# A change to a kernel

A Trainium2 kernel in Tile. Each change is traced through the code before it is run; then its result is given, and at the end why.

## The inputs

From the reference program:

~~~python
kernel_name = 'mk_gnn_preln_d1_gnn_r8_fca230'
_drawn_inputs = setup_inputs
def setup_inputs(seed: int=0):
    np.random.seed(seed)
    _w = jnp.asarray
    def _rec_inputs():
        import jax
        import jax.numpy as jnp
        _gk = jax.random.key(seed)
        x = -0.000202 + 1 * jax.random.normal(jax.random.fold_in(_gk, 1), (6250, 64), jnp.float32)
        _s = jax.random.randint(jax.random.fold_in(_gk, 2), (100000,), 0, 6250, jnp.int32)
        _d = jax.random.randint(jax.random.fold_in(_gk, 3), (100000,), 0, 6250, jnp.int32)
        _loop = jnp.arange(6250, dtype=jnp.int32)
        src = jnp.concatenate([_s, _d, _loop])
        dst = jnp.concatenate([_d, _s, _loop])
        _o = jnp.argsort(dst, stable=True)
        src = src[_o]
        dst = dst[_o]
        edge_attr_64 = -5.16925e-05 + 1.00005 * jax.random.normal(jax.random.fold_in(_gk, 11), (206250, 64), jnp.float32)
        return (x, src, dst, edge_attr_64)
    x, src, dst, edge_attr_64 = _rec_inputs()
    def _L0_gnn_setup():
        import jax, jax.numpy as jnp
        import numpy as np
        N_NODES = 12500
        N_EDGES = 200000
        D = 64
        key = jax.random.key(seed)
        ks = jax.random.split(key, 7)
        x = jax.random.normal(ks[0], (N_NODES, D), dtype=jnp.float32)
        edge_index = jax.random.randint(ks[1], (2, N_EDGES), 0, N_NODES, dtype=jnp.int64)
        edge_attr = jax.random.normal(ks[2], (N_EDGES, D), dtype=jnp.float32)
        s = 1.0 / np.sqrt(D)
        W1 = jax.random.normal(ks[3], (D, D), dtype=jnp.float32) * s
        b1 = jnp.zeros((D,), dtype=jnp.float32)
        W2 = jax.random.normal(ks[4], (D, D), dtype=jnp.float32) * s
        b2 = jnp.zeros((D,), dtype=jnp.float32)
        return {'x': x, 'edge_index': edge_index, 'edge_attr': edge_attr, 'W1': W1, 'b1': b1, 'W2': W2, 'b2': b2}
    _L0_gnn_all = _L0_gnn_setup()
    _L0_gnn_in = {k: v for k, v in _L0_gnn_all.items() if k in ('W1', 'b1', 'W2', 'b2')}
    del _L0_gnn_all
    return {'x': x, 'src': src, 'dst': dst, 'edge_attr_64': edge_attr_64, 'L0_gnn_W1': _L0_gnn_in['W1'], 'L0_gnn_b1': _L0_gnn_in['b1'], 'L0_gnn_W2': _L0_gnn_in['W2'], 'L0_gnn_b2': _L0_gnn_in['b2']}
def setup_inputs(seed=0):
    import zlib
    import numpy as np
    out = dict(_drawn_inputs(seed))
    spreads = {'L0_gnn_b1': (0.0, 0.8), 'L0_gnn_b2': (0.0, 0.8)}
    factors = {}
    for name, (base, spread) in spreads.items():
        noise = np.random.default_rng([zlib.crc32(name.encode()), seed]).standard_normal(out[name].shape)
        drawn = base * np.exp(spread * noise) if base else spread * noise
        out[name] = jnp.asarray(drawn.astype(out[name].dtype))
    for name, factor in factors.items():
        out[name] = (out[name] * factor).astype(out[name].dtype)
    return out
~~~

## The kernel

This version passes the check below. Parts that the changes do not touch are left out, as marked.

~~~python
from contextlib import ExitStack
import concourse.bass as bass
import concourse.tile as tile
from concourse import mybir
from concourse.bass import ds
from concourse.masks import make_identity
from concourse._compat import with_exitstack
F32 = mybir.dt.float32
I32 = mybir.dt.int32
I16 = mybir.dt.int16
BF16 = mybir.dt.bfloat16
F16 = mybir.dt.float16
AF = mybir.ActivationFunctionType
ALU = mybir.AluOpType
AX = mybir.AxisListType
DVE = mybir.EngineType.DVE
N, E, D = 6250, 206250, 64
P = 128
G = 6
GE = P * G
NG = E // GE
TE = E - NG * GE
TP, TG = 71, 6
assert TP * TG == TE
TJ = 3
TD = TJ * P - (TE - P)
C = NG * G
CT = TJ + 1
CP = C + G
W = 32
WB = 512
R = 4
NB = N // (P * R)
TN = N - NB * P * R
EPS = 1e-5
AB = 4
RV = 2
H = 3
PP, RR = 128, 49
NP = PP * RR
assert (PP - 1) * RR < N <= NP
LASTR = N - (PP - 1) * RR
PARTS, BB = 24, 2
S = 32
J = P // S
assert PARTS * BB == RR - 1 and PP == P and PARTS % J == 0
Q = PARTS * S // P
XH = 25
CUTS = [0, 13, 25, 37, 49]
assert CUTS[-1] == RR and XH in CUTS
RAW = 3
F0 = 5
SETS = 3
RG = 2 * SETS
HEAD = 2 * RG - 1
assert (NG + 1 - F0) % HEAD == 0 and SETS == 3
GROUPS = []
for g in range(F0, NG + 1, HEAD):
    GROUPS += [(g, g + 1), (g + 2,), (g + 3, g + 4), (g + 5, g + 6), (g + 7, g + 8), (g + 9, g + 10)]
KS = len(GROUPS)
KD = KS // 2
WHOLE = [gs[0] for gs in GROUPS if len(gs) == 1]
NCH = KS // SETS
CC = SETS * 2 * H
BIAS, STEP, AMONG = 4096, 512, 1024
QW = Q // 2
PLACED = [0, 2, 6, 22, 38, NCH]
RING, AHEAD, EAS = 11, 9, 4
UP, FINE = 2.0 ** 12, 2.0 ** 11
HALF_LAST = 2.0 ** -24 * (1 + 2.0 ** -9)
NUDGE, ODD = 0.12 * 2.0 ** -12, 0.35 * 2.0 ** -12
CHECKS = [NG // 4, NG // 2, 3 * NG // 4, NG - 12]
READY = [min(NG, -(-E * P * R * (c + 1) // (N * GE)) + 1) for c in range(NB)]
# ... lines 74 to 88 left out
):
    nc = tc.nc
    ctx.enter_context(tc.manual_schedule())
    const = ctx.enter_context(tc.tile_pool(name="const", bufs=1))
    work = ctx.enter_context(tc.tile_pool(name="work", bufs=2))
    rank = ctx.enter_context(tc.tile_pool(name="rank", bufs=2))
    dram = ctx.enter_context(tc.tile_pool(name="dram", bufs=1, space=bass.MemoryType.DRAM))
    psum = ctx.enter_context(tc.tile_pool(name="psum", bufs=2, space=bass.MemoryType.PSUM))
    src_sb = const.tile([P, CP], I32, name="src_sb")
    dst_sb = const.tile([P, CP], I32, name="dst_sb")
    FIRST = (F0 + HEAD) * G
    nc.sync.dma_start(out=src_sb[:, :FIRST], in_=src_main[:, :FIRST])
    ln_stack = ExitStack()
    lnp = ln_stack.enter_context(tc.tile_pool(name="ln", bufs=2))
    assert (PP - 1) * RR + XH <= N
    xs = [lnp.tile([PP, n, D], F32, name=f"x{i}", bufs=1) for i, n in enumerate((XH, RR - XH))]
    def x_rows(r, n):
        i = r // XH
        return xs[i][:, r - i * XH:r - i * XH + n]
    eps_sb = const.tile([P, 1], F32, name="eps_sb")
    nc.vector.memset(eps_sb, EPS)
    def x_load(eng, p0, p1, r0, r1, n0):
        i = r0 // XH
        eng.dma_start(out=xs[i][p0:p1, r0 - i * XH:r1 - i * XH].rearrange("p r d -> p (r d)"),
                      in_=bass.AP(tensor=x.tensor, offset=x.offset + n0 * D,
                                  ap=[[RR * D, p1 - p0], [1, (r1 - r0) * D]]))
# ... lines 115 to 122 left out
    warm = const.tile([P, 1], F32, name="warm")
    nc.scalar.activation(warm, eps_sb, AF.Sqrt)
    def tail_load(t_sb, tail):
        flat = tail.rearrange("p j -> (p j)")
        nc.sync.dma_start(out=t_sb[:, CP - CT:CP - 1], in_=flat[:TJ * P].rearrange("(p j) -> p j", j=TJ))
        nc.sync.dma_start(out=t_sb[:, CP - 1:], in_=flat[TE - P:].rearrange("(p j) -> p j", j=1))
    nc.vector.memset(src_sb[:, C:CP - CT], 0.0)
    nc.vector.memset(dst_sb[:, C:CP - CT], 0.0)
    w1_sb = const.tile([P, D], F32, name="w1_sb")
    w2_sb = const.tile([P, D], F32, name="w2_sb")
    b1_sb = const.tile([P, 1], F32, name="b1_sb")
    b2_sb = const.tile([P, D], F32, name="b2_sb")
    ident = lnp.tile([P, P], F32, name="ident", bufs=1)
    make_identity(nc, ident)
    slots = const.tile([P, W], F32, name="slots")
    nc.gpsimd.iota(slots, pattern=[[1, W]], base=1, channel_multiplier=0,
                   allow_small_or_imprecise_dtypes=True)
    ones = const.tile([P, P], F32, name="ones")
    nc.vector.memset(ones, 1.0)
    from0 = const.tile([P, S, H], F16, name="from0")
    nc.gpsimd.iota(from0, pattern=[[1, S], [0, H]], base=AMONG, channel_multiplier=0, allow_small_or_imprecise_dtypes=True)
    ident_b = const.tile([P, P], BF16, name="ident_b")
    nc.vector.tensor_copy(ident_b, ident)
    from_b = const.tile([P, PARTS, H], F16, name="from_b")
    nc.gpsimd.iota(from_b, pattern=[[1, PARTS], [0, H]], base=BIAS // STEP, channel_multiplier=0,
                   allow_small_or_imprecise_dtypes=True)
    ident_h = const.tile([P, P], F16, name="ident_h")
    nc.vector.tensor_copy(ident_h, ident)
    ones_b = const.tile([P, P], F16, name="ones_b")
    nc.vector.memset(ones_b, 1.0)
    ahead_h = const.tile([P, P], F16, name="ahead_h")
    nc.vector.tensor_scalar_mul(ahead_h, ident, float(AMONG))
    weigh_high = const.tile([P, P], F16, name="weigh_high")
    weigh_sign = const.tile([P, P], F16, name="weigh_sign")
    weigh_last = const.tile([P, P], F16, name="weigh_last")
    for t, by in ((weigh_high, FINE), (weigh_sign, 2 * FINE), (weigh_last, -FINE * HALF_LAST)):
        nc.vector.tensor_scalar_mul(t, ident, by)
    upper = const.tile([P, P], F16, name="upper")
    nc.gpsimd.affine_select(out=upper, in_=ones_b, compare_op=ALU.is_gt, fill=0.0, base=0,
                            pattern=[[1, P]], channel_multiplier=-1)
    ids = const.tile([P, Q], F32, name="ids")
# ... lines 164 to 166 left out
    quarter = const.tile([P, 1], F32, name="quarter")
    for j in range(J):
        nc.vector.memset(quarter[j * S:(j + 1) * S], float(j))
    nodes_of = const.tile([P, BB + 1], F32, name="nodes_of")
    nc.gpsimd.iota(nodes_of, pattern=[[PP, BB + 1]], base=1, channel_multiplier=1, allow_small_or_imprecise_dtypes=True)
    hp = const.tile([PP, RR, 2, D], F16, name="hp")
    h_rows = dram.tile([NP, D], F32, name="h_rows")
    z = const.tile([P, N + W], F32, name="z")
    zero = const.tile([P, 1], F32, name="zero")
    nc.vector.memset(zero, 0.0)
    nc.vector.memset(z[:D, N:], 0.0)
    eas = [const.tile([P, 2, G, D], F32, name=f"ea{i}") for i in range(EAS)]
    xgs = [const.tile([P, 2, H, D], F32, name=f"xg{i}") for i in range(RING)]
    RAWS = (F0 + 1) // 2
    set_of = {g: (k, i) for k, gs in enumerate(GROUPS) for i, g in enumerate(gs)}
    set_of.update((g, (g // 2 - RAWS, g % 2)) for g in range(F0))
    def ring(ts, g):
        k, i = set_of[g]
        return ts[(k + RAWS) % len(ts)][:, i]
    raws = {}
    def rows_of(g):
        if g >= F0:
            return ring(xgs, g)
        if g not in raws:
            raws[g] = lnp.tile([P, G, D], F32, name="xr", bufs=F0)
        return raws[g]
    def attr_load(ea, g):
        if g < NG:
            nc.sync.dma_start(out=ea.rearrange("p j d -> p (j d)"),
                              in_=edge_attr[g * GE:(g + 1) * GE, :].rearrange("(p j) d -> p (j d)", j=G))
        else:
            nc.sync.dma_start(out=ea[:, G - CT:G - 1].rearrange("p j d -> p (j d)"),
                              in_=edge_attr[C * P:(C + TJ) * P, :].rearrange("(p j) d -> p (j d)", j=TJ))
            nc.sync.dma_start(out=ea[:, G - 1, :], in_=edge_attr[E - P:, :])
    beats, paces = [], []
    beat = mybir.DependencyInfo(mybir.DependencyClass.Sync, mybir.DependencyReason.ANTI)
    def gather(xg, idx, n, rows, behind=()):
        for j in range(n):
            it = nc.gpsimd.indirect_dma_start(
                out=xg[:, j, :], out_offset=None, in_=rows[:, :],
                in_offset=bass.IndirectOffsetOnAxis(ap=idx[:, j:j + 1], axis=0))
            if j >= n - len(behind):
                tc.add_manual_dep(it.ins, behind[j - n + len(behind)].ins.name, beat, reason="pace")
    def first_col(g):
        return 0 if g < NG else G - CT
    def pool_cols(g):
        return G if g < F0 else 0 if g in WHOLE else G - H
    def fetch(g, behind=()):
        lo, hi = first_col(g), pool_cols(g)
        if hi:
            gather(rows_of(g)[:, lo:], src_sb[:, g * G + lo:g * G + hi], hi - lo, x if g < RAW else h_rows, behind[lo:])
    def load(g, behind=()):
        attr_load(ring(eas, g), g)
        fetch(g, behind)
    def attr_set(k):
        gs = GROUPS[k]
        if len(gs) == 2 and gs[1] < NG:
            g = gs[0]
            nc.sync.dma_start(out=eas[(k + RAWS) % EAS].rearrange("p g j d -> p g (j d)"),
                              in_=edge_attr[g * GE:(g + 2) * GE, :].rearrange("(g p j) d -> p g (j d)", g=2, j=G))
        else:
            for g in gs:
                attr_load(ring(eas, g), g)
    pending = [(g, j) for k in range(AHEAD, KS) for g in GROUPS[k] for j in range(first_col(g), pool_cols(g))]
    assert all(5 * (set_of[g][0] - RING + 1) <= n for n, (g, j) in enumerate(pending))
    def fetch_next(behind):
        if pending:
            g, j = pending.pop(0)
            gather(rows_of(g)[:, j:], src_sb[:, g * G + j:], 1, h_rows, [behind])
    for g in range(RAW):
# ... lines 237 to 239 left out
    part = const.tile([P, NCH, CC], F16, name="part")
    node = const.tile([P, NCH, CC], F16, name="node")
    assert PARTS <= S
    assert 3 * CC * max(to - c for c, to in zip(PLACED, PLACED[1:])) <= 2 * WB
    def in_all(t, n):
        return t[:, :n].unsqueeze(1).to_broadcast([P, RG, n, H])
    def over(t, n):
        return t.rearrange("p (g j) -> p g j", j=H).unsqueeze(2).to_broadcast([P, RG, n, H])
    def stretches(t_sb, c0, c1):
        g0 = F0 + c0 // 2 * HEAD
        t = t_sb[:, g0 * G:(g0 + (c1 - c0) // 2 * HEAD) * G].rearrange("p (e g j) -> p e g j", g=HEAD, j=G)
        return ((t[:, :, :2, G - H:], 0, slice(0, 2)),
                (t[:, :, 2:3].rearrange("p e o (g j) -> p e (o g) j", j=H), 0, slice(2, 4)),
                (t[:, :, 3:RG - 1, G - H:], 0, slice(4, RG)),
                (t[:, :, RG - 1:, G - H:], 1, slice(0, RG)))
    def places(c0, c1):
        n = c1 - c0
        held = [work.tile([P, WB], F32, name="ow").bitcast(I16) for _ in range(2)]
        def at(i):
            return held[i // 3][:, i % 3 * n * CC:][:, :n * CC].rearrange("p (c s) -> p c s", s=CC)
        own, off, row, second, third = at(0), at(1), at(3), at(4), at(5).bitcast(F16)
        for src, w, gs in stretches(src_sb, c0, c1):
            nc.vector.tensor_copy(own.rearrange("p c s -> p (c s)")
                                  .rearrange("p (e w g j) -> p e w g j", w=2, g=RG, j=H)[:, :, w, gs], src)
            yield
        nc.vector.tensor_scalar(row, own, 1.0 / RR, 0.5 / RR + 0.5, op0=ALU.mult, op1=ALU.add)
        yield
        nc.vector.scalar_tensor_tensor(off, row, float(-RR), own, op0=ALU.mult, op1=ALU.add)
        yield
        it = nc.vector.tensor_scalar(second, off, 1.0 / PARTS, (RR + 0.5) / PARTS - 0.5, op0=ALU.mult, op1=ALU.add)
        if c0 == 2:
            paces.append(it)
        yield
        nc.vector.scalar_tensor_tensor(node[:, c0:c1], second, float(PP), row, op0=ALU.mult, op1=ALU.add)
        yield
        nc.vector.tensor_scalar(third, second, float(BB), quarter[:, 0:1], op0=ALU.is_equal, op1=ALU.mult)
        yield
        nc.vector.scalar_tensor_tensor(off, second, float(-PARTS), off, op0=ALU.mult, op1=ALU.add)
        yield
        it = nc.vector.scalar_tensor_tensor(part[:, c0:c1], off, float(RR + BIAS // STEP), third, op0=ALU.add, op1=ALU.add)
        if c0 == 2:
            paces.append(it)
    spot_rows = dram.tile([NCH * CC, P], BF16, name="spot_rows")
    made = {}
    ats, marks, holds, ranks, spot_i = {}, {}, {}, {}, {}
    def rank_at(c):
        ats[c] = rank.tile([P, RG, PARTS, H], F16, name="at")
        nc.vector.tensor_tensor(ats[c], over(part[:, c], PARTS), in_all(from_b, PARTS), ALU.is_equal)
    def rank_count(c):
        ps = psum.tile([P, RG, PARTS, H], F32, name="rows", bufs=1)
        at = ats[c]
        nc.tensor.matmul(ps, upper, at, start=True, stop=False)
        nc.tensor.matmul(ps, ahead_h, at, start=False, stop=False)
        for d in range(1, H):
            last = nc.tensor.matmul(ps[:, :, :, d:], ones_b, at[:, :, :, :H - d], start=False, stop=(d == H - 1))
        if c < 3:
            beats.append(last)
        made[c] = ps
    def rank_of(c):
        ranks[c] = rank.tile([P, CC], F16, name="rank_of")
        with nc.allow_low_precision("a rank and AMONG make a whole number below 2048"):
            nc.vector.tensor_reduce(ranks[c].rearrange("p (g j) -> p g j", j=H),
                                    made.pop(c).rearrange("p g m j -> p g j m"), AX.X, ALU.max)
        yield
        spot_i[c] = rank.tile([P, CC], I16, name="spot_i")
        it = nc.vector.scalar_tensor_tensor(spot_i[c], part[:, c], float(STEP), ranks[c], op0=ALU.mult, op1=ALU.add)
        if c == 0:
            paces.append(it)
    mark_rows = [const.tile([P, RG, S, H], F16, name=f"marks{i}") for i in range(2)]
    for t in mark_rows:
        nc.vector.memset(t, 0.0)
    def rank_marks(c):
        marks[c] = mark_rows[c % 2]
        nc.vector.tensor_tensor(marks[c][:, :, :PARTS], ats.pop(c), over(node[:, c], PARTS), ALU.mult)
    def rank_holds(c):
        holds[c] = rank.tile([P, RG, S, H], F16, name="holds", bufs=1)
        it = nc.vector.tensor_tensor(holds[c], over(ranks[c], S), in_all(from0, S), ALU.is_equal)
        if c == 0:
            paces.append(it)
    def rank_fits(c):
        rk = ranks.pop(c).rearrange("p (g j) -> p g j", j=H)
        pieces = ((0, 2, G - H), (2, 4, 0), (4, RG, G - H)) if c % 2 == 0 else ((0, RG, G - H),)
        for u, to, c0 in pieces:
            g = GROUPS[c * SETS + u // 2][0]
            if c0:
                mine = slot[:, g * G:(g + to - u) * G].rearrange("p (g j) -> p g j", j=G)[:, :, c0:]
            else:
                mine = slot[:, g * G:(g + 1) * G].rearrange("p (g j) -> p g j", j=H)
            nc.vector.scalar_tensor_tensor(mine, rk[:, u:to], float(AMONG + S), mine, op0=ALU.is_lt, op1=ALU.mult)
            yield
    def rank_turn(c):
        turned = psum.tile([CC, P], BF16, name="rows", bufs=1)
        nc.tensor.transpose(turned, spot_i.pop(c).bitcast(BF16), ident_b)
        made[c] = turned
    def rank_turned(c):
        turned = made.pop(c)
        sp = rank.tile([CC, P], BF16, name="sp")
        nc.scalar.copy(sp, turned)
        nc.sync.dma_start(out=spot_rows[c * CC:(c + 1) * CC, :], in_=sp)
    lines = {}
    def source(c):
        n = RG // 2
        ps = psum.tile([n * S, 2, n * S], F32, name="rows", bufs=1)
        mk, oh = marks.pop(c), holds.pop(c)
        for u in range(2):
            for t in range(H):
                row = lambda a: a[:, u * n:(u + 1) * n, :, t].rearrange("p g s -> p (g s)")
                last = nc.tensor.matmul(ps[:, u], row(mk), row(oh), start=(t == 0), stop=(t == H - 1))
        if c < 2:
            beats.append(last)
        made[c] = ps
    def sourced(c):
        ps, n = made.pop(c), RG // 2
        col = rank.tile([PARTS, RG * S], I16, name="source")
        for i in range(n):
            nc.scalar.copy(col.rearrange("m (u i s) -> m u i s", u=2, s=S)[:, :, i],
                           ps[i * S:i * S + PARTS, :, i * S:(i + 1) * S])
        e, odd = divmod(c, 2)
        if not odd:
            lines[e] = dram.tile([SETS, PARTS, 4 * S], I16, name="source_row", bufs=3)
        u = odd * RG
        for to in (4, 6) if not odd else (8, 12):
            d, v, n = u // 4, u % 4 * S, (to - u) * S
            nc.sync.dma_start(out=lines[e][d, :, v:v + n], in_=col[:, (u - odd * RG) * S:][:, :n])
            u = to
    half_banks = [psum.tile([P, 512], F32, name=f"half{i}", bufs=1) for i in range(3)]
    pick_banks = [psum.tile([P, 2, 512], F32, name=f"pick{i}", bufs=1) for i in range(2)]
# ... lines 367 to 369 left out
    def next_turn():
        turns_made[0] += 1
        return turns[turns_made[0] % 4]
    def ln_head(r, n):
        xv = x_rows(r, n)
        s = lnp.tile([PP, n], F32, name="ln_s")
        nc.vector.tensor_reduce(s, xv, AX.X, ALU.add)
        nc.vector.tensor_scalar_mul(s, s, 1.0 / D)
        nc.vector.tensor_tensor(xv, xv, s.unsqueeze(2).to_broadcast([PP, n, D]), ALU.subtract)
        sq = lnp.tile([PP, n, D], F32, name="ln_sq")
        nc.scalar.activation(sq, xv, AF.Square)
        return r, n, sq
    def ln_var(r, n, sq):
        v = lnp.tile([PP, n], F32, name="ln_v")
        nc.vector.tensor_reduce(v, sq, AX.X, ALU.add)
        nc.scalar.activation(v, v, AF.Sqrt, bias=eps_sb[:PP], scale=1.0 / D)
        return r, n, v
    def ln_rows(r, n, v):
        h = x_rows(r, n)
        nc.vector.reciprocal(v, v)
        nc.vector.tensor_scalar_mul(v, v, UP)
        nc.vector.scalar_tensor_tensor(h, h, 0.0, v.unsqueeze(2).to_broadcast([PP, n, D]),
                                       op0=ALU.max, op1=ALU.mult)
        nc.sync.dma_start(
            out=h_rows.rearrange("(p r) d -> p r d", r=RR)[:, r:r + n].rearrange("p r d -> p (r d)"),
            in_=h.rearrange("p r d -> p (r d)"),
        )
        return r, n, h
    turned_rows = []
    def ln_turn(r, m, h):
        for i in range(0, m, 4):
            n = min(4, m - i)
            pt = next_turn()[:D].rearrange("d (u p) -> d u p", u=4)
            for u in range(n):
                nc.tensor.transpose(pt[:, u, :], h[:, i + u, :], ident[:PP, :PP])
            turned_rows.append((pt, r + i, n))
    def ln_turned():
        zv = z[:D, :NP].rearrange("d (p r) -> d p r", r=RR)
        for pt, r, n in turned_rows:
            nc.scalar.activation(zv[:, :, r:r + n], pt[:, :n].rearrange("d u p -> d p u"), AF.Copy, scale=1.0 / UP)
        turned_rows.clear()
    def ln_parts(r, m, h):
        hi, lo = hp[:, r:r + m, 0], hp[:, r:r + m, 1]
        rest = lnp.tile([PP, m, D], F32, name="rest")
        sign = lnp.tile([PP, m, D], F16, name="sign")
        nc.scalar.copy(hi, h)
        nc.scalar.mul(rest, h, FINE)
        yield
        nc.vector.scalar_tensor_tensor(rest, hi, -FINE, rest, op0=ALU.mult, op1=ALU.add)
        nc.vector.scalar_tensor_tensor(lo, hi, NUDGE, rest, op0=ALU.mult, op1=ALU.add)
        yield
        nc.vector.tensor_tensor(rest, lo, rest, ALU.subtract)
        nc.vector.scalar_tensor_tensor(sign, hi, ODD, rest, op0=ALU.mult, op1=ALU.is_lt)
        yield
        nc.vector.tensor_scalar(sign, sign, -2.0, 1.0, op0=ALU.mult, op1=ALU.add)
        nc.vector.tensor_tensor(hi, hi, sign, ALU.mult)
    def add_attr(y, xg, ea):
        nc.vector.scalar_tensor_tensor(y, xg, 1.0 / UP, ea, op0=ALU.mult, op1=ALU.add)
    def combine(xg, ea, n):
        add_attr(xg[:, :n], xg[:, :n], ea[:, :n])
        nc.scalar.activation(ea[:, :n], xg[:, :n], AF.Relu)
        return ea
    left = const.tile([P, CP], I16, name="left")
    flag = const.tile([1, 1], I32, name="flag")
    most = const.tile([P, len(CHECKS)], F32, name="most")
    def find_left(i):
        lo = CHECKS[i - 1] * G if i else 0
        hi = CHECKS[i] * G if i + 1 < len(CHECKS) else CP
        lf, sl = left[:, lo:hi], slot[:, lo:hi]
        nc.vector.tensor_scalar(lf, sl, 1.0, None, op0=ALU.is_lt)
        yield
        nc.vector.scalar_tensor_tensor(lf, sl, float(W), lf, op0=ALU.is_gt, op1=ALU.add)
        yield
        nc.vector.scalar_tensor_tensor(lf, dst_sb[:, lo:hi], 1.0, lf, op0=ALU.add, op1=ALU.mult)
        if hi == CP:
            nc.vector.memset(left[:TD, CP - 1:], 0.0)
        yield
        nc.vector.tensor_reduce(most[:, i:i + 1], lf, AX.X, ALU.max)
        yield
        if hi < CP:
            return
        done = const.tile([1, NG + 1], F32, name="done")
        for c in range(-1, NB):
            to = READY[c + 1] + 1 if c + 1 < NB else NG + 1
            fr = READY[c] + 1 if c >= 0 else 0
            if fr < to:
                nc.vector.memset(done[:, fr:to], float(P * R * (c + 1)))
        nc.vector.tensor_tensor(done, base, done, ALU.is_lt)
        yield
        late = const.tile([1, 1], F32, name="late")
        nc.vector.tensor_reduce(late, done, AX.X, ALU.max)
        nc.vector.tensor_reduce(most[:, :1], most, AX.X, ALU.max)
        pf = psum.tile([P, R * D], F32, name="rows", bufs=1)
        nc.tensor.matmul(pf[0:1, 0:1], most[:, :1], ones[:, 0:1], start=True, stop=True)
        nc.vector.tensor_tensor(flag, late, pf[0:1, 0:1], ALU.add)
    starts = {}
    def starts_for(g):
        if 0 <= g <= NG and g not in starts:
            g -= g % RV
            n = min(RV, NG + 1 - g)
            _, vals = nc.values_load_multi_w_load_instructions(
                dst_sb[0:1, g * G:(g + n - 1) * G + 1:G], engines=(DVE,), min_val=0, max_val=N - 1,
                skip_runtime_bounds_check_because="dst holds numbers of nodes")
            for k, v in enumerate(vals):
                starts[g + k] = v
    backs, sources, spots, found, picked, halves = {}, {}, {}, {}, {}, [0]
    def source_load(d):
        sources[d] = rank.tile([P, PARTS * 4 * S], I16, name="sources", bufs=1)
        nc.sync.dma_start(out=sources[d], in_=lines[d // SETS][d % SETS].rearrange("(o m) s -> o (m s)", o=1)
                          .to_broadcast([P, PARTS * 4 * S]))
    def spot_load(d):
        spots[d] = rank.tile([P, 4 * H * P], BF16, name="spots", bufs=1)
        nc.sync.dma_start(out=spots[d], in_=spot_rows[d * 4 * H:(d + 1) * 4 * H, :]
                          .rearrange("(o t) s -> o (t s)", o=1).to_broadcast([P, 4 * H * P]))
    def find(d):
        found[d] = hot.tile([P, PARTS * BB + J, 4, S], F16, name="found")
        nc.vector.tensor_scalar(found[d][:, BB * PARTS:].rearrange("p m u s -> p (m u s)"),
                                sources[d][:, :J * 4 * S], nodes_of[:, BB:], None, op0=ALU.is_equal)
        yield
        for b in range(BB):
            for m in (0, PARTS // 2):
                nc.vector.tensor_scalar(
                    found[d][:, b * PARTS + m:b * PARTS + m + PARTS // 2].rearrange("p m u s -> p (m u s)"),
                    sources[d][:, m * 4 * S:(m + PARTS // 2) * 4 * S], nodes_of[:, b:b + 1], None, op0=ALU.is_equal)
                yield
        sources.pop(d)
    def back(d):
        backs[d] = hot.tile([P, QW, 2, 4 * H, P], F16, name="backs")
        for q in range(QW):
            for w in range(2):
                nc.vector.tensor_scalar(backs[d][:, q, w].rearrange("p t s -> p (t s)"), spots[d].bitcast(I16),
                                        ids[:, w * QW + q:w * QW + q + 1], None, op0=ALU.is_equal)
                yield
        spots.pop(d)
    across, turned = {}, {}
    def next_half():
        halves[0] += 1
        return half_banks[halves[0] % 3]
    def across_of(d, q):
        ps = next_half()
        if q == 0:
            nc.tensor.matmul(ps, hp[:, RR - 1].rearrange("p t d -> p (t d)"),
                             found[d][:, BB * PARTS:].rearrange("p m u s -> p (m u s)"), start=True, stop=False)
        for j in range(J):
            m = q * J + j
            for b in range(BB):
                last = nc.tensor.matmul(ps[:, j * P:(j + 1) * P], hp[:, b * PARTS + m].rearrange("p t d -> p (t d)"),
                                        found[d][:, b * PARTS + m].rearrange("p u s -> p (u s)"),
                                        start=(b == 0 and q > 0), stop=(b == BB - 1 and (q > 0 or j == J - 1)))
        beats.append(last)
        across[d, q] = hot.tile([P, 4, J, S], F16, name="across", bufs=3)
        nc.scalar.copy(across[d, q].rearrange("p u j s -> p j u s"), ps.rearrange("p (j u s) -> p j u s", j=J, u=4))
    def turn_of(d, q):
        ps, ac = next_half(), across.pop((d, q))
        for u in range(4):
            last = nc.tensor.matmul(ps[:, u * P:(u + 1) * P], ac[:, u].rearrange("p j s -> p (j s)"), ident_h,
                                    start=True, stop=True)
        turned[d, q] = ps
        return last
    def turn_out(d, q):
        if q == 0:
            picked[d] = hot.tile([P, Q, 4, 2 * D], F16, name="picked")
        nc.scalar.copy(picked[d][:, q].rearrange("p u d -> p (u d)"), turned.pop((d, q)))
    def pick(k, i, t):
        d, u = k // 2, k % 2 * 2 + i
        ps = pick_banks[k % 2][:, i, :2 * H * D].rearrange("p (w t d) -> p w t d", w=2, t=H)
        for q in range(Q):
            it = nc.tensor.matmul(ps[:, :, t], backs[d][:, q % QW, q // QW, u * H + t, :],
                                  picked[d][:, q, u].rearrange("p (w d) -> p w d", w=2), start=(q == 0), stop=(q == Q - 1))
            if (u * H + t) % 2 == q // QW and q % QW == QW - 1 and (u * H + t) % (2 * H) < 2 * H - 1:
                fetch_next(it)
    def norm_edges(xg):
        s = work.tile([P, G], F32, name="raw_s")
# ... lines 543 to 546 left out
        sq = lnp.tile([P, G, D], F32, name="raw_sq")
        nc.scalar.activation(sq, xg, AF.Square)
        fill()
        v = work.tile([P, G], F32, name="raw_v")
        paces.append(nc.vector.tensor_reduce(v, sq, AX.X, ALU.add))
        nc.scalar.activation(v, v, AF.Sqrt, bias=eps_sb, scale=1.0 / D)
        fill()
        nc.vector.reciprocal(v, v)
        it = nc.vector.scalar_tensor_tensor(xg, xg, 0.0, v.unsqueeze(2).to_broadcast([P, G, D]),
                                       op0=ALU.max, op1=ALU.mult)
        paces.append(it)
    aggs, hots, msgs = {}, {}, {}
    def sum_into_z(g):
        at = starts[g]
        nc.vector.tensor_tensor(z[:, ds(at, W)], z[:, ds(at, W)], aggs.pop(g), ALU.add)
    def one_hot(gs):
        n = len(gs) * G
        g = gs[0]
        oh = work.tile([P, 2 * G, W], F32, name="oh", bufs=2)
        mine = slots if g < F0 else slots_in[set_of[g][0] % 2]
        it = nc.vector.tensor_tensor(
            oh[:, :n], slot[:, g * G:g * G + n].unsqueeze(2).to_broadcast([P, n, W]),
            mine.unsqueeze(1).to_broadcast([P, n, W]), ALU.is_equal)
        if g < F0:
            paces.append(it)
        for i, g in enumerate(gs):
            hots[g] = oh[:, i * G:(i + 1) * G]
    def first_messages(g):
        ea, xg = ring(eas, g), rows_of(g)
        if g < RAW:
            norm_edges(xg)
            nc.vector.tensor_tensor(ea, ea, xg, ALU.add)
        else:
            add_attr(ea, xg, ea)
        nc.scalar.activation(ea, ea, AF.Relu)
        msgs[g] = ea
    fetched = {}
    def picks_of(k):
        return pick_banks[k % 2][:, :, :2 * H * D].rearrange("p i (w s) -> p i w s", w=2)
    def decode_parts(k):
        both = work.tile([P, 2, 2, H * D], F16, name="both", bufs=1)
        minus = work.tile([P, 2, H * D], F16, name="minus", bufs=1)
        nc.scalar.copy(both, picks_of(k))
        nc.scalar.activation(minus, both[:, :, 0], AF.Relu, scale=-1.0)
        fetched[k] = both, minus
    def decode_sum(k):
        both, minus = fetched.pop(k)
        for i in range(2):
            terms = (weigh_high, both[:, i, 0]), (weigh_sign, minus[:, i]), (ident_h, both[:, i, 1]), (weigh_last, minus[:, i])
            for j, (weights, rows) in enumerate(terms):
                nc.tensor.matmul(picks_of(k)[:, i, 0], weights, rows, start=(j == 0), stop=(j == len(terms) - 1))
    def decode(k):
        n = len(GROUPS[k])
        ea, xg = eas[(k + RAWS) % EAS][:, :n], xgs[(k + RAWS) % RING]
        h = picks_of(k)[:, :, 0]
        to = ea[:, :, G - H:].rearrange("p g j d -> p g (j d)") if n == 2 else ea[:, 0].rearrange("p (i j) d -> p i (j d)", i=2)
        nc.vector.scalar_tensor_tensor(to, h, 1.0 / (UP * FINE), to, op0=ALU.mult, op1=ALU.add)
        yield
        if n == 2:
            nc.vector.scalar_tensor_tensor(ea[:, :, :G - H].rearrange("p g j d -> p g (j d)"), xg.rearrange("p g j d -> p g (j d)"),
                                           1.0 / UP, ea[:, :, :G - H].rearrange("p g j d -> p g (j d)"), op0=ALU.mult, op1=ALU.add)
            yield
    def messages(k):
        gs = GROUPS[k]
        msg = eas[(k + RAWS) % EAS][:, :len(gs)]
        nc.scalar.activation(msg, msg, AF.Relu)
        for i, g in enumerate(gs):
            msgs[g] = msg[:, i]
    def window_of(g):
        k, i = set_of[g]
        if k < -1:
            return pick_banks[1][:, i, 3 * P + (k + RAWS) * W:][:, :W]
        return pick_banks[k % 2][:, i, 3 * P:][:, :W]
    def window_sum(g):
        lo, oh, msg, pa = first_col(g), hots.pop(g), msgs.pop(g), window_of(g)
        for j in range(lo, G):
            i = (j - lo) % 2
            last = nc.tensor.matmul(pa[i * D:(i + 1) * D], msg[:, j, :], oh[:, j, :], start=(j < lo + 2), stop=(j >= G - 2))
        aggs[g] = pa
        return last
    xbs = {}
    def old_rows(c):
        n0 = c * P * R
        p, r = (P, R) if c < NB else (TN, 1)
        xb = work.tile([P, R, D], F32, name="xb")
        nc.sync.dma_start(out=xb[:p, :r].rearrange("p r d -> p (r d)"),
                          in_=x[n0:n0 + p * r, :].rearrange("(p r) d -> p (r d)", r=r))
        return xb
    def parts_of(c):
        if c < NB:
            return (slice(0, D), 0, P // 2, R), (slice(D, P), P // 2, P // 2, R)
        return ((slice(0, D), 0, TN, 1),)
    def hidden(c):
        p1 = psum.tile([P, P // 2 * R], F32, name="rows", bufs=1)
        xb = xbs.pop(c) if c in xbs else old_rows(c)
        h1 = work.tile([P, R, P // 2], F32, name="h1").rearrange("f r p -> f (r p)")
        for at, p0, p, r in parts_of(c):
            n0 = c * P * R + p0 * r
            nc.tensor.matmul(p1[at, :p * r], w1_sb, z[:, n0:n0 + p * r], start=True, stop=True)
        rows = slice(0, at.stop)
        nc.scalar.activation(h1[rows, :p * r].rearrange("d (r p) -> d r p", r=r),
                             p1[rows, :p * r].rearrange("d (p r) -> d r p", r=r), AF.Relu, bias=b1_sb[rows])
        return h1, xb
    def result(c, h1, xb, bank=None):
        p2 = psum.tile([P, R * D], F32, name="rows", bufs=1) if bank is None else bank[:, :R * D]
        for at, p0, p, r in parts_of(c):
            for k in range(r):
                nc.tensor.matmul(p2[p0:p0 + p, k * D:(k + 1) * D], h1[at, k * p:(k + 1) * p], w2_sb[at],
                                 start=True, stop=True)
        p = p0 + p
        o = work.tile([P, R, D], F32, name="o")
        nc.scalar.copy(o[:p, :r].rearrange("p r d -> p (r d)"), p2[:p, :r * D])
        return o, xb
    def base_rows(c, xb):
        p, r = (P, R) if c < NB else (TN, 1)
        nc.vector.tensor_tensor(xb[:p, :r], xb[:p, :r], b2_sb[:p].unsqueeze(1).to_broadcast([p, r, D]), ALU.add)
    def store(c, o, xb, queue=nc.sync):
        n0 = c * P * R
        p, r = (P, R) if c < NB else (TN, 1)
        nc.vector.tensor_tensor(o[:p, :r], o[:p, :r], xb[:p, :r], ALU.add)
        queue.dma_start(out=out[n0:n0 + p * r, :].rearrange("(p r) d -> p (r d)", r=r),
                        in_=o[:p, :r].rearrange("p r d -> p (r d)"))
    hid, res = {}, {}
    def blocks_behind(gs):
        for c in sorted(hid):
            res[c] = result(c, *hid.pop(c))
        for c in range(NB):
            if READY[c] in gs:
                hid[c] = hidden(c)
    def blocks_out():
        for c in sorted(res):
            if c not in ready:
                ready.add(c)
            else:
                base_rows(c, res[c][1])
                store(c, *res.pop(c))
    ready = set()
    def groups_of(k):
        if k >= 0:
            return GROUPS[k]
        return [g for g in range(F0) if set_of[g][0] == k]
    def chunk(i, then):
        if i % (2 * SETS) == 0 and 0 <= i // (2 * SETS) < NCH:
            then(i // (2 * SETS))
    def is_set(k):
        return 0 <= k < KS
    searches = []
    def sums(k):
        for g in groups_of(k):
            last = window_sum(g)
        beats.append(last)
    def adds(k):
        for g in groups_of(k):
            sum_into_z(g)
            yield
    def weave(*steps):
        steps = [step for step in steps if step is not None]
        while steps:
            steps = [step for step in steps if next(step, True) is None]
    def counting(k, *steps):
        for step in steps:
            c, r = divmod(k + COUNTED[step], SETS)
            if r == 0 and 0 <= c < NCH:
                weave(step(c))
    def counted_by_columns(k):
        for step in (rank_of, rank_at, rank_marks, rank_holds, rank_fits):
            c, r = divmod(k + COUNTED[step], SETS)
            if r == 0 and 0 <= c < NCH:
                yield from step(c) or (None,)
    COUNTED = {rank_at: 13, rank_count: 11, rank_of: 10, rank_turn: 9,
               rank_turned: 9, rank_marks: 9, rank_holds: 9, rank_fits: 9, source: 8, sourced: 8}
    def searching(u):
        for c, to in zip(PLACED[2:], PLACED[3:]):
            if u == max(0, 2 * RG * (c // 2) - 60):
                searches.append(places(c, to))
        if searches and next(searches[0], True):
            searches.pop(0)
    def across_at(a):
        if a < KD * Q:
            across_of(*divmod(a, Q))
    def turn_at(a):
        if a < KD * Q:
            turn_of(*divmod(a, Q))
            turn_out(*divmod(a, Q))
    def other_steps(k):
        if k:
            one_hot(GROUPS[k - 1])
            yield
        if k > 1:
            yield from adds(k - 3)
        for g in groups_of(k - 2):
            starts_for(g)
        searching(2 * k)
        yield
        blocks_out()
        yield
        searching(2 * k + 1)
    def compares(k):
        d, odd = divmod(k, 2)
        if not odd and d + 2 < KD:
            yield from find(d + 2)
        if odd and d + 1 < KD:
            yield from back(d + 1)
    behind = []
    def both_units(k):
        d, odd = divmod(k, 2)
        if k:
            decode_parts(k - 1)
        turn_at(3 * k + 6)
        across_at(3 * k + 8)
        if k:
            decode_sum(k - 1)
        if k > 1:
            messages(k - 2)
        decoded, compared, others = decode(k - 1) if k else iter(()), compares(k), other_steps(k)
        for _ in range(3):
            next(compared, None)
        for _ in range(3):
            next(others, None)
            next(compared, None)
            next(decoded, None)
        if not odd and d + 3 < KD:
            source_load(d + 3)
        if odd and d + 2 < KD:
            spot_load(d + 2)
        weave(decoded, compared, counted_by_columns(k), others)
        behind.extend(groups_of(k - 4))
        for s in range(3):
            if s:
                turn_at(3 * k + 6 + s)
                across_at(3 * k + 8 + s)
            if s == 0:
                counting(k, source, rank_turn)
            if s == 1:
                counting(k, sourced, rank_turned)
                if k % SETS == 2:
                    blocks_behind(behind)
                    behind.clear()
            if s == 2:
                counting(k, rank_count)
                if k % SETS == 0:
                    blocks_behind(behind)
                    behind.clear()
                if k:
                    sums(k - 2)
                if is_set(k + EAS - 2):
                    attr_set(k + EAS - 2)
            for t in range(2):
                pick(k, *divmod(2 * s + t, H))
        for g in GROUPS[k]:
            if g in CHECKS:
                searches.append(find_left(CHECKS.index(g)))
    def fill():
        while split:
            if next(split[0], True) is None:
                return
            split.pop(0)
    slot = const.tile([P, CP], I16, name="slot")
    base = const.tile([1, NG + 1], F32, name="base")
    def bases():
        nc.vector.tensor_copy(dst_sb[0:1, C:C + 1], dst_sb[0:1, CP - CT:CP - CT + 1])
        nc.vector.tensor_copy(base, dst_sb[0:1, 0:C + 1:G])
        pb = psum.tile([P, P * R], F32, name="rows", bufs=1)
        nc.tensor.matmul(pb[:, :NG + 1], ones[0:1, :], base, start=True, stop=True)
        return pb
    def slots_of_edges(pb):
        it = nc.vector.scalar_tensor_tensor(
            slot[:, :C].rearrange("p (g j) -> p g j", j=G),
            dst_sb[:, :C].rearrange("p (g j) -> p g j", j=G), 1.0,
            pb[:, :NG].unsqueeze(2).to_broadcast([P, NG, G]), op0=ALU.add, op1=ALU.subtract)
        paces.append(it)
        nc.vector.scalar_tensor_tensor(
            slot[:, CP - CT:], dst_sb[:, CP - CT:], 1.0,
            pb[:, NG:NG + 1].to_broadcast([P, CT]), op0=ALU.add, op1=ALU.subtract)
        nc.vector.memset(slot[:TD, CP - 1:], 0.0)
        nc.vector.memset(slot[:, C:CP - CT], 1.0)
    for _ in places(0, 2):
        pass
    rank_at(0)
    quarters = list(zip(CUTS, CUTS[1:]))
    heads = [ln_head(r, to - r) for r, to in quarters[:2]]
    rows = []
    for r, to in quarters[2:]:
        v = ln_var(*heads.pop(0))
        heads.append(ln_head(r, to - r))
        rows.append(ln_rows(*v))
    for v in [ln_var(*heads.pop(0)) for _ in range(2)]:
        rows.append(ln_rows(*v))
    rank_count(0)
    nc.scalar.copy(z[D:], zero[D:].to_broadcast([P - D, N + W]))
    weave(rank_of(0))
    rank_marks(0)
    rank_turn(0)
# ... lines 840 to 843 left out
    pb = bases()
    split = [ln_parts(*r) for r in rows]
    nc.sync.dma_start(out=w1_sb[:D], in_=w1)
    nc.sync.dma_start(out=w1_sb[D:], in_=w1)
# ... lines 848 to 851 left out
    for _ in places(2, PLACED[2]):
        pass
    slots_of_edges(pb)
    weave(rank_fits(0))
    load(RAW, paces[:1])
    source_load(0)
    spot_load(0)
    for g in range(F0):
# ... lines 860 to 867 left out
        if g == 1:
            weave(rank_of(1))
            rank_marks(1)
            rank_turn(1)
            rank_holds(1)
            weave(rank_fits(1))
        if g == 2:
            rank_turned(1)
# ... lines 876 to 880 left out
        ln_turned()
        if g < len(rows):
            ln_turn(*rows[g])
        if g >= 1:
            beats.append(window_sum(g - 1))
# ... lines 886 to 901 left out
    for step in (rank_of, rank_marks, rank_holds, rank_fits, rank_turn, rank_turned, source, sourced):
        weave(step(2))
    rank_at(3)
    rank_count(3)
    weave(rank_of(3))
    rank_at(4)
    ln_stack.close()
    hot = ctx.enter_context(tc.tile_pool(name="hot", bufs=2))
    weave(find(0))
    source_load(1)
    weave(back(0))
    for q in range(Q):
        across_of(0, q)
        if q:
            turn_at(q - 1)
    spot_load(1)
    weave(find(1))
    turn_at(Q - 1)
    across_at(Q)
    across_at(Q + 1)
    source_load(2)
    for to in slots_in:
        nc.vector.tensor_copy(to, slots)
    weave(adds(-3))
    weave(adds(-2))
    for k in range(KS):
        both_units(k)
    assert not searches and not pending
    any_left = nc.values_load(flag[0:1, 0:1], min_val=0, max_val=P * N)
    xbs[NB] = old_rows(NB)
    decode_parts(KS - 1)
    decode_sum(KS - 1)
    decoded, summed = decode(KS - 1), adds(KS - 3)
    messages(KS - 2)
    one_hot(GROUPS[KS - 1])
    weave(decoded, summed)
    messages(KS - 1)
    for k in (KS - 2, KS - 1):
        for g in groups_of(k):
            starts_for(g)
    sums(KS - 2)
    weave(adds(KS - 2))
    sums(KS - 1)
    for g in range(KS - 4, KS - 1):
        behind.extend(groups_of(g))
    blocks_behind(behind)
    for c in sorted(res):
        base_rows(c, res[c][1])
        store(c, *res.pop(c))
    weave(adds(KS - 1))
    ends = dict(hid)
    for c in range(NB):
        if READY[c] in groups_of(KS - 1):
            ends[c] = hidden(c)
    ends[NB] = hidden(NB)
    for c in sorted(ends):
        base_rows(c, ends[c][1])
    for i, c in enumerate(sorted(ends)):
        res[c] = result(c, *ends[c], half_banks[i])
    for c in sorted(res):
        store(c, *res[c], nc.scalar if c == NB else nc.sync)
    def all_windows(msg, lf, n):
        for w in range(0, N, WB):
            wn = min(WB, N - w)
            lw = work.tile([P, G], F32, name="lw")
            nc.vector.tensor_scalar(lw[:, :n], lf, float(w), None, op0=ALU.subtract)
            pw = psum.tile([D, WB], F32, name="rows", bufs=1)
            for j in range(n):
                ow = work.tile([P, WB], F32, name="ow")
                nc.vector.tensor_scalar(ow[:, :wn], wide[:, :wn], lw[:, j:j + 1], None, op0=ALU.is_equal)
                nc.tensor.matmul(pw[:, :wn], msg[:, j, :], ow[:, :wn], start=(j == 0), stop=(j == n - 1))
            nc.vector.tensor_tensor(z[:D, w:w + wn], z[:D, w:w + wn], pw[:, :wn], ALU.add)
    wide = hot.tile([P, PARTS * BB + J, 4, S], F16, name="found").rearrange("p m u s -> p (m u s)").bitcast(F32)[:, :WB]
    with tc.If(any_left > 0):
        nc.gpsimd.iota(wide, pattern=[[1, WB]], base=1, channel_multiplier=0, allow_small_or_imprecise_dtypes=True)
        with tc.For_i(0, NG, 1) as i:
            idx = work.tile([P, G], I32, name="idx")
            lf = work.tile([P, G], F32, name="lf")
# ... lines 980 to 996 left out
_OUTS = [((N, D), 'float32')]
def kernel(x, src, dst, edge_attr_64, L0_gnn_W1, L0_gnn_b1, L0_gnn_W2, L0_gnn_b2):
    import numpy as _np
    import concourse.bacc as _bacc
    import concourse.tile as _tile
    from concourse import mybir as _mybir
    from concourse.bass_utils import run_bass_kernel_spmd as _run
    def groups(a):
        a = _np.asarray(a)
        main = a[:NG * GE].reshape(NG, P, G).transpose(1, 0, 2).reshape(P, NG * G)
        return main, a[NG * GE:].reshape(TP, TG)
# ... lines 1008 to 1015 left out
    for name, a in ins.items():
        a = _np.ascontiguousarray(a)
        arrays[f"in_{name}_dram"] = a
        args.append(nc.dram_tensor(f"in_{name}_dram", a.shape, _mybir.dt.from_np(a.dtype), kind="ExternalInput").ap())
    for i, (shape, dtype) in enumerate(_OUTS):
        dt = _mybir.dt.from_np(_np.dtype(dtype))
        args.append(nc.dram_tensor(f"out_{i}_dram", shape, dt, kind="ExternalOutput").ap())
    with _tile.TileContext(nc) as tc:
        kernel_body(tc, *args)
    r = _run(nc, [arrays], core_ids=[0])
    got = tuple(r.results[0][f"out_{i}_dram"] for i in range(len(_OUTS)))
    return got[0]
~~~

## The check

Each version is built for the chip and then run in the instruction-level simulator with its race detector on. The run must end, and the outputs must be finite and agree with the reference within bounds. A version can fail by a data race, a semaphore race, a deadlock, NaN or inf, wrong values, a read of memory that it has not written, or a refusal by the build. The simulator fills memory that was never written with NaN and refuses most reads of bytes that still belong to an earlier tile. Tile gives a tile its slot at its first write; tiles of one tag take their slots in the order in which the code first writes them, while other ready work may be reordered; a deadlock over slots is found when the kernel is built.

## Change 1, to the kernel above

~~~diff
--- before.py
+++ after.py
@@ -583,18 +583,18 @@
     fetched = {}
     def picks_of(k):
         return pick_banks[k % 2][:, :, :2 * H * D].rearrange("p i (w s) -> p i w s", w=2)
-    def decode_parts(k):
-        both = work.tile([P, 2, 2, H * D], F16, name="both", bufs=1)
-        minus = work.tile([P, 2, H * D], F16, name="minus", bufs=1)
-        nc.scalar.copy(both, picks_of(k))
-        nc.scalar.activation(minus, both[:, :, 0], AF.Relu, scale=-1.0)
-        fetched[k] = both, minus
-    def decode_sum(k):
-        both, minus = fetched.pop(k)
-        for i in range(2):
-            terms = (weigh_high, both[:, i, 0]), (weigh_sign, minus[:, i]), (ident_h, both[:, i, 1]), (weigh_last, minus[:, i])
-            for j, (weights, rows) in enumerate(terms):
-                nc.tensor.matmul(picks_of(k)[:, i, 0], weights, rows, start=(j == 0), stop=(j == len(terms) - 1))
+    def decode_parts(k, i):
+        if i == 0:
+            fetched[k] = (work.tile([P, 2, 2, H * D], F16, name="both", bufs=2),
+                          work.tile([P, 2, H * D], F16, name="minus", bufs=2))
+        both, minus = fetched[k]
+        nc.scalar.copy(both[:, i], picks_of(k)[:, i])
+        nc.scalar.activation(minus[:, i], both[:, i, 0], AF.Relu, scale=-1.0)
+    def decode_sum(k, i):
+        both, minus = fetched[k]
+        terms = (weigh_high, both[:, i, 0]), (weigh_sign, minus[:, i]), (ident_h, both[:, i, 1]), (weigh_last, minus[:, i])
+        for j, (weights, rows) in enumerate(terms):
+            nc.tensor.matmul(picks_of(k)[:, i, 0], weights, rows, start=(j == 0), stop=(j == len(terms) - 1))
     def decode(k):
         n = len(GROUPS[k])
         ea, xg = eas[(k + RAWS) % EAS][:, :n], xgs[(k + RAWS) % RING]
@@ -728,12 +728,14 @@
         if a < KD * Q:
             turn_of(*divmod(a, Q))
             turn_out(*divmod(a, Q))
-    def other_steps(k):
+    def banked_steps(k):
         if k:
+            yield from decode(k - 1)
             one_hot(GROUPS[k - 1])
             yield
         if k > 1:
             yield from adds(k - 3)
+    def other_steps(k):
         for g in groups_of(k - 2):
             starts_for(g)
         searching(2 * k)
@@ -750,34 +752,31 @@
     behind = []
     def both_units(k):
         d, odd = divmod(k, 2)
-        if k:
-            decode_parts(k - 1)
-        turn_at(3 * k + 6)
-        across_at(3 * k + 8)
-        if k:
-            decode_sum(k - 1)
-        if k > 1:
-            messages(k - 2)
-        decoded, compared, others = decode(k - 1) if k else iter(()), compares(k), other_steps(k)
+        compared, others = compares(k), other_steps(k)
         for _ in range(3):
             next(compared, None)
-        for _ in range(3):
             next(others, None)
-            next(compared, None)
-            next(decoded, None)
         if not odd and d + 3 < KD:
             source_load(d + 3)
         if odd and d + 2 < KD:
             spot_load(d + 2)
-        weave(decoded, compared, counted_by_columns(k), others)
+        weave(compared, counted_by_columns(k), others)
         behind.extend(groups_of(k - 4))
         for s in range(3):
-            if s:
-                turn_at(3 * k + 6 + s)
-                across_at(3 * k + 8 + s)
+            if s == 0 and k:
+                decode_sum(k - 1, 0)
+            turn_at(3 * k + 6 + s)
+            if s == 0 and k:
+                decode_parts(k - 1, 1)
+            across_at(3 * k + 8 + s)
             if s == 0:
                 counting(k, source, rank_turn)
+                if k > 1:
+                    messages(k - 2)
             if s == 1:
+                if k:
+                    decode_sum(k - 1, 1)
+                weave(banked_steps(k))
                 counting(k, sourced, rank_turned)
                 if k % SETS == 2:
                     blocks_behind(behind)
@@ -791,6 +790,7 @@
                     sums(k - 2)
                 if is_set(k + EAS - 2):
                     attr_set(k + EAS - 2)
+                decode_parts(k, 0)
             for t in range(2):
                 pick(k, *divmod(2 * s + t, H))
         for g in GROUPS[k]:
@@ -929,8 +929,9 @@
     assert not searches and not pending
     any_left = nc.values_load(flag[0:1, 0:1], min_val=0, max_val=P * N)
     xbs[NB] = old_rows(NB)
-    decode_parts(KS - 1)
-    decode_sum(KS - 1)
+    decode_sum(KS - 1, 0)
+    decode_parts(KS - 1, 1)
+    decode_sum(KS - 1, 1)
     decoded, summed = decode(KS - 1), adds(KS - 3)
     messages(KS - 2)
     one_hot(GROUPS[KS - 1])
~~~

### Trace

1. The diff, hunk by hunk.
   - `decode_parts(k, i)` and `decode_sum(k, i)` now work on one half. Tags `both` and `minus` in `work` go from `bufs=1` to `bufs=2`. They touch `pick_banks[k % 2][:, i]`, columns 0-383.
   - `banked_steps(k)` takes `decode(k - 1)`, `one_hot` and `adds(k - 3)`. `other_steps` keeps `starts_for`, `searching` and `blocks_out`.
   - In `both_units`, `compared` is advanced 3 times before `source_load`/`spot_load` instead of 6. Turn and across for s=0 come after the compares. `messages(k - 2)` moves to s=0, `weave(banked_steps(k))` to s=1, `decode_parts(k, 0)` to s=2.
   - The tail finishes set KS-1 in three calls.

2. Sizes: NG = 206250 // 768 = 268. There are 264/11 = 24 patterns of six sets, so KS = 144, KD = 72, NCH = 48, CC = 18, Q = 6, QW = 3.

3. Is half 0 complete when `decode_parts(k, 0)` copies it? `pick(k, *divmod(2 * s + t, H))` gives (0,0),(0,1) at s=0, (0,2),(1,0) at s=1 and (1,1),(1,2) at s=2. The copy sits in s=2 ahead of its picks, so all of i=0 is written. Half 1 is read at s=0 of unit k+1, after (1,2). Both are written before they are read.

4. Does a `start=True` destroy a partial sum in the shared banks? Each pick closes its Q=6 chain within one call, and each `decode_sum` half closes its four matmuls. `window_sum` begins at column `3*P` = 384, outside 0-383. The Trainium skill's PSUM page says `first_mm` clears bits over the bank and quadrants, not data, so finished neighbours survive. Window chains alternate partitions 0-63 and 64-127, different quadrants. Nothing open is interrupted.

5. Does `decode_sum` overwrite what it still needs? It writes `picks_of(k)[:, i, 0]`, while its operands are `both[:, i, 0]`, `both[:, i, 1]` and `minus[:, i]`, copied beforehand for that same i. In the tail: sum 0, parts 1, sum 1; parts 0 of set 143 ran in unit 143. For k=0 no sum is called; unit 1 begins with sum(0,0), and `fetched[0]` exists from unit 0. Operands are F16 SBUF as before, and ScalarE reads PSUM legally.

6. Windows: in unit k, `adds(k - 3)` reads bank (k-1)%2, summed in unit k-1. `sums(k - 2)` overwrites the window in bank k%2, last read by `adds(k - 4)` in unit k-1. At k=2, `adds(-1)` follows `sums(-1)` from k=1. `starts` for k-3 were loaded by unit k-1. `messages(k - 2)` needs `decode(k - 2)`, run in unit k-1 at s=1, and precedes `sums(k - 2)` at s=2. The order is kept.

7. Attributes: `attr_set(k + 2)` uses `eas[(k + 5) % 4]`, the slot of set k-2, after `sums(k - 2)` in code. `one_hot(GROUPS[k - 1])` takes the `oh` slot of k-3, read by `sums(k - 3)` in unit k-1. Both are ordinary tracked reuse.

8. Gathers: `decode(k - 1)` reads `xgs` and is now behind the s=0 picks, which issue `fetch_next`. Can a gather of set s overwrite set s-11 before its decode in unit s-10? The condition issues one gather at each of x=0..4 (x = 3i+t): two at s=0, two at s=1, one at s=2. The dangerous ones are n = 5(s-10) and the next. Two-group sets give 6 pending columns; sets with k%6 = 1 give none. Starting n: set 9 at 0, 10 at 6, 11 at 12, 12 at 18, 14 at 24, 15 at 30, 16 at 36. Dangerous n: set 10: 0,1; 11: 5,6; 12: 10,11; 14: 20,21; 15: 25,26. The tightest is set 14, first gathered at n=24, unit 4, x=4, s=2, after `decode(3)` at s=1 of unit 4. Thirty columns per six sets keep that slack to the end, and the short last set only lowers the count at its end.

9. Ring uses: `find(d + 2)` in unit 2d takes the `found` slot of d, whose last across is a = 6d+5 in unit 2d-1. `back(d + 1)` replaces `backs[d - 1]`, last picked in unit 2d-1. `next_half` still alternates turn and across in the same sequence.

10. `sources` and `spots` have `bufs=1`. `find` holds five compares, `back` six. Three are issued, then `source_load(d + 3)` or `spot_load(d + 2)` writes the next tile, with two or three reads of the old one still to come. Does that corrupt or stop? They are separate tiles, and the new one receives its slot only after the old tile's accessors, so old data is not lost. The DMA sits on the sync queue. The remaining compares sit on VectorE and need only the loaded tile, `nodes_of` or `ids`, and the `found`/`backs` slot already held. Do columns woven between them need a later sync DMA? `rank_of` reads `rows` from an earlier unit; the other rank steps read SBUF. No cycle between the queues is visible, only a late load. How `manual_schedule` places such a write cannot be seen, so some risk of a slot deadlock at build stays.

11. `rows` (one slot): `rank_count` at k%3=1, s=2 is read by `rank_of` in unit k%3=2. `searching` now runs ahead of `rank_of`; could `find_left` take `rows` in between? Only its final piece does. CHECKS[-1] = 256 lies in set 137, so its six steps run in units 138-140. The last `rank_of` is at k = 131. No holder remains. `places` uses no PSUM and now runs earlier, ahead of `rank_at`.

12. Generators: `others` has two yields and is exhausted by the third `next`; `weave` drops it. `banked_steps(0)` is empty. At k=1 it decodes and makes `one_hot` without adds.

13. Space: extra `both` 1536 B and `minus` 768 B per partition. The printed tiles: const about 98,600 with `slots_in` assumed [P, W] F32, hot 77,824, rank 13,632, work 18,240; total about 208,300 B of about 208 KiB. About 4,700 B remain; left-out tiles of the fallback loop are unseen. The printed lines fit. PSUM stays at 3 + 4 + 1 banks.

14. Weighing: no certain fault was found. The riskiest accesses are the early `source_load`/`spot_load` over one slot, closed by release after all accessors and by independent queues, and the gather into `xgs`, closed by the count in step 8. The forecast is a pass, with a slot deadlock at build as the chief alternative.

Verdict before the run: it passes the check (chance of passing: 68 in 100).

### Result

The version passed the check.

## Why change 1 passed

A near version read memory that it had not written, or went out of bounds:

~~~text
RuntimeError: Attempt to read data for sbuf tensor part_222 (id: 53) accessed memory that's uninitialized
~~~

From that version to this one:

~~~diff
--- before.py
+++ after.py
@@ -729,10 +729,12 @@
             turn_of(*divmod(a, Q))
             turn_out(*divmod(a, Q))
-    def other_steps(k):
+    def banked_steps(k):
         if k:
+            yield from decode(k - 1)
             one_hot(GROUPS[k - 1])
             yield
         if k > 1:
             yield from adds(k - 3)
+    def other_steps(k):
         for g in groups_of(k - 2):
             starts_for(g)
@@ -752,6 +754,7 @@
         d, odd = divmod(k, 2)
         compared, others = compares(k), other_steps(k)
-        for _ in range(2):
+        for _ in range(3):
             next(compared, None)
+            next(others, None)
         if not odd and d + 3 < KD:
             source_load(d + 3)
@@ -774,5 +777,5 @@
                 if k:
                     decode_sum(k - 1, 1)
-                    weave(decode(k - 1))
+                weave(banked_steps(k))
                 counting(k, sourced, rank_turned)
                 if k % SETS == 2:
~~~

The tight place is set 5. `searching` appends `places(6, 22)` at u = 0, since `max(0, 2 * RG * (c // 2) - 60)` is max(0, 36 - 60). That generator has ten yields, so `part[:, c0:c1]` is written on its eleventh advance. With two advances per unit this is u = 10, `searching(2 * k)` at k = 5. `COUNTED` puts `rank_at(6)` in the same unit (5 + 13 = 18 = 3 · 6), and it reads `part[:, 6]`. There is no slack.

Here `next(others, None)` runs three times before the weave, and `other_steps` begins with `starts_for` and `searching(2 * k)`, so the columns are written first.

In the near version `others` is not advanced beforehand. Its `one_hot` and the two steps of `adds(2)` come ahead of `searching(10)`, which falls in round 4. `counted_by_columns(5)` ends `rank_of(5)` and issues `rank_at(6)` in round 2. The message names `part_222` as uninitialized; the columns read are likely 6.

The kernel before the change advanced `others` three times early, which placed `searching(10)` in round 1. The rule comes from the code's order and from the message.

On a chip. No chip run of this version is shown, and a pass in the simulator leaves that open.

The trace in hindsight. No step decided it: step 11 says `places` "now runs earlier, ahead of `rank_at`" and does not count the zero slack of unit 5. Step 14's "riskiest accesses" leave that place out.

Step 13 is false. "hot 77,824" should be 78,848: `found` 26,624, `backs` 36,864, `across` 3,072, `picked` 12,288. With the step's other sums the "total about 208,300" is about 209,320, and "About 4,700 B remain" is about 3,700. That step also assumed the shape of `slots_in`.

The pass settles the doubts of steps 10 and 13: the early `source_load` and `spot_load` over `bufs=1` do not deadlock, and the tiles fit. Step 8's gather count holds on recount.

To carry over. When steps are moved between generators that a kernel advances by count, number the advances up to each producer's last write and find the unit and round of its first reader; here `places(6, 22)` and `rank_at(6)` meet in unit 5 with no slack.
